# A change to a kernel

A Trainium2 kernel in raw Bass. Each change is traced through the code before it is run; then its result is given, and at the end why.

## The inputs

From the reference program:

~~~python
kernel_name = 'mk_prb_d1_jaxref_r8_6924f2'
~~~

The reference program's inputs, by name, type and shape:

~~~text
L0_attn_hidden_states: float32 [2, 1024, 512]
L0_attn_Wq: float32 [4096, 512]
L0_attn_Wkr: float32 [512, 512]
L0_attn_Wdk: float32 [512, 512]
L0_attn_Wupk: float32 [512, 512]
L0_attn_Wupv: float32 [1024, 512]
L0_attn_Wo: float32 [512, 4096]
L0_ffn_W_gate: float16 [1792, 512]
L0_ffn_W_up: float16 [1792, 512]
L0_ffn_W_down: float16 [512, 1792]
~~~

## The kernel

This version passes the check below. Parts that the changes do not touch are left out, as marked.

~~~python
import itertools
from contextlib import ExitStack
import concourse.bass as bass
from concourse import mybir
F32 = mybir.dt.float32
F32R = mybir.dt.float32r
F16 = mybir.dt.float16
BF16 = mybir.dt.bfloat16
ACT = mybir.ActivationFunctionType
ALU = mybir.AluOpType
AX = mybir.AxisListType
HI, LO = 0, 1
PASSES = ((HI, HI), (HI, LO), (LO, HI))
P = 128
B, S, D = 2, 1024, 512
HEADS, KVH, DH = 32, 8, 128
GRP = HEADS // KVH
HALF = DH // 2
RH = 32
KC = D // P
C = 512
CC = C // P
M = 1792
MB = M // P
TB = S // P
CHUNK = 512
CT = CHUNK // P
CHUNKS = B * S // CHUNK
FFW = 3 * C
EPS = 1e-5
MASKED = -1e30
RING = 4
G_XT = 0
G_CT = G_XT + KC
G_KR = G_CT + CC
G_KN = G_KR + KVH // 2
G_V = G_KN + KVH // 2
GROUPS = G_V + 2 * CT
STORED = range(G_KR, GROUPS)
TURNS = KVH // 2
SPLITS = GROUPS - TURNS
def split_no(n):
    return n + 1 if n < G_KR else n + 1 - TURNS
def stores_upto(slot, n):
    return sum(4 if m < G_V else 1 for m in STORED if m % RING == slot and m <= n)
UNITS = B * KVH * TB
BATCH = KVH * TB
EARLY = 2
AHEAD = 4
SPLIT_BLOCKS = 8
KB = 1024
SHORT = 6 * P
def unit_kv(n):
    return n // TB
ORDER = (3, 2, 1, 0, 4, 6, 5, 7)
def unit_block(n):
    return ORDER[n % TB]
def key_blocks(n):
    return unit_block(n) + 1
def first_key_block(n):
    return sum(key_blocks(m) for m in range(n))
def query_of(n, j):
    return n // AHEAD * AHEAD + j
def score_parts(W):
    return 1 if W <= 512 else 2
PLACES = (("S", 0, 0.0), ("W", 0, 0.15), ("S", 1, 0.2), ("S", 2, 0.3), ("S", 3, 0.7), ("Q", 0, 1.0))
LAG = 3
OPENING = [("Q", 0, 0), ("Q", 1, 0), ("Q", 2, 0), ("S", 0, 0), ("Q", 3, 0), ("S", 0, 1), ("Q", 4, 0),
           ("S", 0, 2), ("Q", 5, 0), ("S", 0, 3)]
def product_order(units):
    out = []
    for k in range(units + 2):
        blocks = key_blocks(k - 1) if 1 <= k <= units else 0
        tiles = []
        for j in range(blocks + LAG):
            tiles += [("T", k - 1, j)] * (j < blocks)
            tiles += [("PV", k - 1, j - LAG)] * (LAG <= j)
        tiles = tiles[:2 * blocks]
        first_pv = min(LAG, blocks)
        step = [(i + 0.5, 1, e) for i, e in enumerate(tiles)]
        for order, (kind, j, place) in enumerate(PLACES):
            n = k + {"S": 0, "Q": AHEAD, "W": -2}[kind]
            if kind == "Q" and k < EARLY:
                continue
            if 0 <= n < units:
                at = place * len(tiles) if k >= EARLY else 0.0
                if kind == "W":
                    at = min(at, first_pv + 0.4)
                step.append((at, 2 if at >= len(tiles) else 0, order, (kind, n, j)))
        step = [e[-1] for e in sorted(step, key=lambda e: (e[0], e[1], e[2] if len(e) > 3 else 0))]
        if k == 0:
            step = OPENING
        out += step
    return out
PRODUCTS = product_order(UNITS)
def is_last(kind, n, j):
    return kind == "PV" and j == key_blocks(n) - 1
URGENT = {"T": 0, "PV": 0, "W": 0, "NORM": 0, "INV": 1, "QL": 1, "EXP": 2, "S": 2, "Q": 3}
def followers(kind, n, j):
    cols = key_blocks(n) * P / 1000
    if kind == "S":
        return [("dve", "S", n, j, 1.04 * cols + 0.08, 0.1), ("act", "EXP", n, j, 0.98 * cols + 0.15, 0.2),
                ("dve", "INV", n, j, 0.12, 0.06), ("pool", "NORM", n, j, 1.83 * cols + 0.03, 0.05)]
    if kind == "Q":
        return [("dve", "Q", n, j, 1.97, 0.05), ("pool", "Q", n, j, 1.1, 0.1),
                ("act", "QL", n, j, 0.55, 0.1), ("pool", "QL", n, j, 1.1, 0.1)]
    if kind == "W":
        return [("dve", "W", n, j, 0.61, 0.1)]
    if kind == "T" or is_last(kind, n, j):
        return [("act", kind, n, j, 0.53, 0.08), ("dve", kind, n, j, 0.61, 0.1)]
    return []
def product_needs(kind, n, j, tiles):
    if kind == "Q":
        return [("dve", "Q", n - 1, 0)] if n >= AHEAD else []
    if kind == "W":
        return [("dve", "PV", n, key_blocks(n) - 1)]
    if kind == "S":
        head = n * GRP + j - 2
        return [("pool", "QL", query_of(n, j), 0)] + ([("dve", "S", head // GRP, head % GRP)] if head >= 0 else [])
    if kind == "T":
        return [("pool", "NORM", n, GRP - 1)] + [("dve", "T", *t) for t in tiles[-2:-1]]
    return [("dve", "T", n, j)] + ([("dve", "W", n - 1, 0)] if j == 0 and n else [])
def product_cost(kind, n, j):
    if kind == "S":
        return max(3 * key_blocks(n) * P * 0.00045, 0.33)
    return {"Q": 2.72, "T": 0.44, "PV": 0.72, "W": 2.72}[kind]
def orders():
    engines = ("act", "dve", "pool")
    ready = {e: [] for e in engines}
    busy = dict.fromkeys(engines, False)
    done, taken, tiles = {}, {e: [] for e in engines}, []
    pe_free, at, calendar, serial = 0.0, 0, [(0.0, 0, "pe", None)], itertools.count(1)
    def note(t, what, item):
        heapq_push(calendar, (t, next(serial), what, item))
    while calendar:
        now, _, what, item = calendar.pop(0)
        if what == "ready":
            ready[item[0][0]].append((URGENT[item[0][1]], now, next(serial), item))
        elif what == "free":
            busy[item] = False
        elif what == "done":
            done[item[0][:4]] = now
            if item[1:]:
                note(now + 0.08, "ready", item[1:])
        while at < len(PRODUCTS) and pe_free <= now + 1e-9:
            event = PRODUCTS[at]
            needs = product_needs(*event, tiles)
            if any(d not in done for d in needs):
                break
            begin = max([pe_free] + [done[d] + 0.1 for d in needs])
            if begin > now + 1e-9:
                note(begin, "pe", None)
                break
            at += 1
            if event[0] == "T":
                tiles.append(event[1:])
            pe_free = begin + product_cost(*event)
            note(pe_free, "pe", None)
            chain = followers(*event)
            if chain:
                note(pe_free + 0.2, "ready", chain)
        for e in engines:
            if ready[e] and not busy[e]:
                chain = min(ready[e])[-1]
                ready[e].remove(min(ready[e]))
                busy[e] = True
                taken[e].append(chain[0][1:4])
                note(now + chain[0][4], "free", e)
                note(now + chain[0][4] + chain[0][5], "done", chain)
    return taken
def heapq_push(calendar, entry):
    calendar.append(entry)
    calendar.sort(key=lambda x: x[:2])
ORDERS = orders()
def wait(engine, signal, count):
    if count > 0:
        engine.wait_ge(signal, count)
def program(nc, a, scr, out):
    with ExitStack() as ctx:
        edge = -(-nc.sbuf_base // 64) * 64
        def sb(name, offset, shape, dt=F32):
            return nc.alloc_sbuf_tensor_at(name, shape, dt, offset=edge + offset)
        def sem(name):
            return ctx.enter_context(nc.semaphore(name))
# ... lines 185 to 187 left out
        var_eps = sb("var_eps", 640, [P, CT])
        power = sb("power", 672, [P, CT])
        rstd = sb("rstd", 704, [P, CT])
        nmax = sb("nmax", 736, [P, 8])
        seen = sb("seen", 768, [P, 8])
        rsum = sb("rsum", 800, [P, 8])
        rinv = sb("rinv", 832, [P, 8])
        mask = sb("mask", 1 * KB, [P, S], BF16)
        w_raw = ff_out = sb("w_raw", 3 * KB, [P, 4, 512])
        w_raw2 = sb("w_raw2", 11 * KB, [P, 4, 512])
        stage = sb("stage", 19 * KB, [P, RING, 2, 512], F32R)
        xT = sb("xT1", 35 * KB, [P, 2, KC, CHUNK], F32R)
        ff_w = sb("ff_w", 51 * KB, [P, 2, FFW], F32R)
        silu = sb("silu", 63 * KB, [P, 512])
        h32 = sb("h32", 65 * KB, [P, 512])
        ff_raw = sb("ff_raw", 67 * KB, [P, 2, FFW], F16)
        hT = sb("hT", 73 * KB, [P, 2, 2, 512], F32R)
        pT = sb("pT", 3 * KB, [P, 4, 2, 512], F32R)
        oT = sb("oT", 19 * KB, [P, 2, 512], F32R)
        prob = [sb("short_prob", 23 * KB, [P, GRP, SHORT]), sb("long_prob", 35 * KB, [P, GRP, S])]
        acc = sb("acc", 51 * KB, [P, TB, D])
        late_qT = sb("late_qT", 67 * KB, [P, GRP, 2, 512], F32R)
        wkr = sb("wkr", 83 * KB, [P, 2, KC, 512], F32R)
        x_in = sb("x_in", 99 * KB, [P, CT, D])
        xn = sb("xn", 107 * KB, [P, CT, D])
        wdk = sb("wdk", 115 * KB, [P, 2, KC, C], F32R)
        wupk = sb("wupk", 131 * KB, [P, 2, CC, 512], F32R)
        cT = sb("cT", 147 * KB, [P, 2, CC, CHUNK], F32R)
        wupv = sb("wupv", 163 * KB, [P, 2, 2, CC, 512], F32R)
        k_cos = sb("k_cos", 195 * KB, [P, 2, 512])
        k_sin = sb("k_sin", 199 * KB, [P, 2, 512])
        ktab = sb("ktab", 203 * KB, [P, 2, 512])
        first_raw = sb("first_raw", 73 * KB, [P, 4, 512])
        late_raw = sb("late_raw", 51 * KB, [P, 4, 512])
        x2T = sb("xT2", 83 * KB, [P, 2, 2, KC, CHUNK], F32R)
        kT = [sb(f"kT{e}", (115 + 72 * e) * KB, [P, 2, S], F32R) for e in range(2)]
        qtab = sb("qtab", 123 * KB, [P, 2, S])
        v_sb = [sb(f"v_sb{e}", (131 + 68 * e) * KB, [P, 2, TB, DH], F32R) for e in range(2)]
        wq = sb("wq", 139 * KB, [P, 2, 2, KC, DH], F32R)
        wo_a = sb("wo_a", 163 * KB, [P, 2, 2, 2, D], F32R)
        wo_b = sb("wo_b", 179 * KB, [P, 2, 2, D], F32R)
        q_cos = sb("q_cos", 195 * KB, [P, 512])
        q_sin = sb("q_sin", 197 * KB, [P, 512])
        opening_wq = kT[1][:].rearrange("p m (x k d) -> p m x k d", x=2, k=KC)
        qT = [sb("early_qT", 147 * KB, [P, GRP, 2, 512], F32R), late_qT]
        with ExitStack() as banks:
            ring = [banks.enter_context(nc.psum_tensor(f"ring{i}", [P, 512], F32)) for i in range(RING)]
            down = [banks.enter_context(nc.psum_tensor(f"down{i}", [P, 512], F32)) for i in range(CT)]
        with ExitStack() as banks:
            qb, ob, ptb0, ptb1 = (banks.enter_context(nc.psum_tensor(x, [P, 512], F32))
                                  for x in ("qb", "ob", "ptb0", "ptb1"))
            scores = [banks.enter_context(nc.psum_tensor(f"scores{i}", [P, 1024], F32)) for i in range(2)]
        ptb = [ptb0, ptb1]
        first_qb = (qb, ob, ptb0, ptb1)
        ident_ready = sem("ident_ready")
        w_loaded = [sem(f"w_loaded{i}") for i in range(5)]
        x_half = [sem(f"x_half{h}") for h in range(2)]
        w_hi = sem("w_hi")
        w_split = sem("w_split")
        wk_hi = sem("wk_hi")
# ... lines 248 to 293 left out
        q_split = sem("q_split")
# ... lines 295 to 303 left out
        oT_hi = sem("oT_hi")
        o_split = sem("o_split")
# ... lines 306 to 310 left out
        pieces = [(0, raw[0][:, k], wdk[:, HI, k], wdk[:, LO, k]) for k in range(KC)]
        pieces += [(3 + v, raw[3 + v][:], wupv[:, HI, v], wupv[:, LO, v]) for v in range(2)]
        key_pieces = [(1, raw[1][:], wkr[:, HI], wkr[:, LO]), (2, raw[2][:], wupk[:, HI], wupk[:, LO])]
        GE = B * KVH
        def load_wq(sp, m):
            ge, h = m // TB, m % GRP
            if m >= 2:
                sp.wait_ge(q_done, m - 1 if m >= AHEAD + 2 else m - AHEAD + 1)
            sp.dma_start(wq[:, m % 2].bitcast(F32).rearrange("p x k d -> p (x k d)"),
                         scr["w"][ge % KVH * 4 + h // 2, :, h % 2].rearrange("p x d -> p (x d)"))\
                .then_inc(wq_loaded[m % 2], 16)
        def load_k(sp, ge):
            if ge >= 2:
                sp.wait_ge(s_done, (ge - 1) * TB * GRP)
            for x in range(S // CHUNK):
                sp.dma_start(kT[ge % 2][:, :, x * CHUNK:(x + 1) * CHUNK].bitcast(F32),
                             scr["k"][ge % KVH, :, ge // KVH * 2 + x]).then_inc(k_loaded[ge % 2], 16)
        def load_v(sp, ge):
            if ge >= 2:
                sp.wait_ge(o_done, (ge - 1) * TB)
            sp.dma_start(v_sb[ge % 2][:].bitcast(F32),
                         scr["v"][ge % KVH // 4, :, :, ge // KVH * TB:ge // KVH * TB + TB,
                                  ge % 4 * DH:ge % 4 * DH + DH]).then_inc(v_loaded[ge % 2], 16)
        def load_wo_a(sp, ge):
            if ge >= 2:
                sp.wait_ge(w_done, (ge - 1) * TB)
            sp.dma_start(wo_a[:, ge % 2].bitcast(F32).rearrange("p h x d -> p (h x d)"),
                         scr["w"][ge % KVH * 4 + 2].rearrange("p h x d -> p (h x d)"))\
                .then_inc(wo_a_loaded[ge % 2], 16)
        def load_wo_b(sp, ge):
            if ge:
                sp.wait_ge(wo_b_used, ge)
            sp.dma_start(wo_b[:].bitcast(F32).rearrange("p h x d -> p (h x d)"),
                         scr["w"][ge % KVH * 4 + 3].rearrange("p h x d -> p (h x d)"))\
                .then_inc(wo_b_loaded, 16)
        def load_queries_x(sp, b, x):
            if b:
                sp.wait_ge(q_done, b * BATCH - TB + x * AHEAD + AHEAD)
            sp.dma_start(x2T[:, x].bitcast(F32).rearrange("p a k s -> p (a k s)"),
                         scr["xT"][b * 2 + x].rearrange("p a k s -> p (a k s)")).then_inc(x_ready[x], 16)
        def load_acc(sp, b, i):
            sp.dma_start(acc[:, i], scr["ffn"][b * TB + i]).then_inc(acc_ready[i], 16)
        def store_out(sp, b, n):
            sp.wait_ge(acc_done, (b + 1) * BATCH - TB + n + 1)
            sp.dma_start(out[b, :, unit_block(n)], acc[:, unit_block(n)]).then_inc(out_stored, 16)
        def query_bank(n):
            if n < AHEAD + EARLY:
                return first_qb[n % AHEAD]
            return qb
        def turning(n):
            if 0 < n < AHEAD:
                return prob[1][:, n, 0:512], prob[1][:, n, 512:1024]
            return q_cos[:], q_sin[:]
        def early_x(sp):
            sp.wait_ge(emptied, (CHUNKS - 1) * GROUPS + G_KN)
            sp.wait_ge(xT_stored, 16 * 2)
            load_queries_x(sp, 0, 0)
        def early_keys(sp):
            sp.wait_ge(emptied, (CHUNKS - 1) * GROUPS + G_KR)
            for s in range(RING):
                sp.wait_ge(stored[s], 16 * stores_upto(s, GROUPS) * 2)
            load_k(sp, 0)
            sp.dma_start(qtab[:], a["qtab"]).then_inc(tab2, 16)
        def early_rest(sp, m):
            if m == 2:
# ... lines 376 to 378 left out
                load_v(sp, 0)
            elif m == 3:
                load_wq(sp, 0)
                load_wq(sp, 1)
            elif m == 4:
                load_wo_a(sp, 0)
            elif m in (5, 6):
                sp.dma_start(x2T[:, 1, m - 5].bitcast(F32).rearrange("p k s -> p (k s)"),
                             scr["xT"][1, :, m - 5].rearrange("p k s -> p (k s)")).then_inc(opening_loaded, 16)
            elif m == MB - 1:
                for h in range(2):
                    sp.dma_start(opening_wq[:, h].bitcast(F32).rearrange("p x k d -> p (x k d)"),
                                 scr["w"][1, :, h].rearrange("p x d -> p (x d)")).then_inc(opening_loaded, 16)
                load_wo_b(sp, 0)
        def begin_heads(sp):
# ... lines 394 to 398 left out
            sp.sem_inc(x_ready[1], 16)
            for m in range(AHEAD, AHEAD + 2):
                load_wq(sp, m)
            sp.wait_ge(down_done, CHUNKS * MB)
# ... lines 403 to 405 left out
            load_v(sp, 1)
            sp.wait_ge(q_done, AHEAD)
            load_k(sp, 1)
        def keys_sync(sp):
            def load_x(c):
                wait(sp, xn_ready, c * CT)
                sp.dma_start(x_in[:], a["x"][c]).then_inc(x_loaded, 16)
            def load_tab(c):
                wait(sp, emptied, (c - 1) * GROUPS + G_KN)
                sp.dma_start(ktab[:], a["ktab"][c]).then_inc(tab_loaded, 16)
            def load_ff(c, m, o):
                wait(sp, down_cast, c * MB + m - 1)
                sp.dma_start(ff_raw[:, o], a["ffw"][m]).then_inc(ff_loaded[o], 16)
            def fetch_w(c, u):
                wait(sp, w_kept_lo, c * SPLIT_BLOCKS + u - 1)
                sp.dma_start(w_raw2[:, u % 2 * 2:u % 2 * 2 + 2], a["wqo"][c * SPLIT_BLOCKS + u])\
                    .then_inc(w_fetched[u % 2], 16)
            def keep_w(c, u):
                wait(sp, w_kept_lo, c * SPLIT_BLOCKS + u + 1)
                sp.dma_start(scr["w"][c * SPLIT_BLOCKS + u].rearrange("p h x d -> p (h x d)"),
                             stage[:, u % 2 * 2:u % 2 * 2 + 2].bitcast(F32)
                             .rearrange("p h x d -> p (h x d)")).then_inc(w_kept[u % 2], 16)
            def chunk(c, last=False):
                wait(sp, emptied, c * GROUPS + G_CT)
                sp.dma_start(scr["xT"][c].rearrange("p a k s -> p (a k s)"),
                             xT[:].bitcast(F32).rearrange("p a k s -> p (a k s)")).then_inc(xT_stored, 16)
                load_ff(c, 0, 0)
                load_ff(c, 1, 1)
                if last:
                    early_keys(sp)
                else:
                    load_x(c + 1)
                for n in STORED:
                    s = n % RING
                    if n == G_KN:
                        early_x(sp) if last else load_tab(c + 1)
                    if n == G_V + 6:
                        load_ff(c, 2, 0)
                    if n < G_KN:
                        wait(sp, k_split, c * TURNS + n - G_KR + 1)
                    else:
                        wait(sp, emptied, c * GROUPS + n + 1)
                    if n < G_V:
                        for q in range(4):
                            if n < G_KN:
                                head, row = 2 * (n - G_KR) + q % 2, q // 2 * HALF
                            else:
                                head, row = 2 * (n - G_KN) + q // 2, q % 2 * HALF + RH
                            sp.dma_start(scr["k"][head, row:row + RH, c], stage[q * RH:(q + 1) * RH, s].bitcast(F32))\
                                .then_inc(stored[s], 16)
                    else:
                        t, v = (n - G_V) // 2, (n - G_V) % 2
                        sp.dma_start(scr["v"][v, :, :, c * CT + t], stage[:, s].bitcast(F32)).then_inc(stored[s], 16)
                wait(sp, w_split, len(pieces))
                wait(sp, wk_split, len(key_pieces))
                wait(sp, ff_stored, c * 16)
                sp.dma_start(ff_out[:], a["x"][c]).then_inc(res_loaded, 16)
                for m in range(2, MB + 1):
                    if 2 < m < MB:
                        load_ff(c, m, m % 2)
                    u = m - 7
                    if 0 <= u:
                        keep_w(c, u)
                    if -2 <= u < SPLIT_BLOCKS - 2:
                        fetch_w(c, u + 2)
                    if last:
                        early_rest(sp, m)
# ... lines 473 to 489 left out
        def keys_gpsimd(pool):
            nc.gpsimd.memset(power[:], -0.5).then_inc(ident_ready, 1)
            nc.gpsimd.memset(ident[:], 0.0).then_inc(ident_ready, 1)
            wait(pool, ident_ready, 2)
# ... lines 494 to 496 left out
            def rstd_of(c):
                for h in range(2):
                    wait(pool, ln_step, c * 4 + 2 * h + 2)
                    nc.gpsimd.tensor_tensor(rstd[:, 2 * h:2 * h + 2], var_eps[:, 2 * h:2 * h + 2],
                                            power[:, 2 * h:2 * h + 2], ALU.pow).then_inc(rstd_ready, 1)
            def turn(c):
                for i in range(TURNS):
                    kc, ks = k_cos[:, i % 2], k_sin[:, i % 2]
                    wait(pool, emptied, c * GROUPS + G_KR + i + 1)
                    nc.gpsimd.tensor_tensor(kc, kc, ks, ALU.add).then_inc(k_turned, 1)
            rstd_of(0)
# ... lines 508 to 511 left out
            for n, (_, src, hi, lo) in enumerate(key_pieces):
                wait(pool, wk_hi, n + 1)
                nc.gpsimd.tensor_tensor(lo, src, hi.bitcast(F32), ALU.subtract).then_inc(wk_split, 1)
            for c in range(CHUNKS):
                turn(c)
                if c + 1 < CHUNKS:
                    rstd_of(c + 1)
        def keys_scalar(act):
            def split_weights(some, done):
                for loaded, src, hi, _ in some:
                    wait(act, w_loaded[loaded], 16)
                    nc.scalar.activation(hi, src, ACT.Copy).then_inc(done, 1)
            def cast_gate_up(c, m, o):
                wait(act, ff_loaded[o], (c * MB + m + (2 - o)) * 8)
                wait(act, up_done, c * MB + m - 1)
                nc.scalar.activation(ff_w[:, o, 0:2 * C], ff_raw[:, o, 0:2 * C], ACT.Copy)\
                    .then_inc(gate_up_cast, 1)
            def cast_down(c, m, o):
                wait(act, down_done, c * MB + m - 1)
                nc.scalar.activation(ff_w[:, o, 2 * C:], ff_raw[:, o, 2 * C:], ACT.Copy)\
                    .then_inc(down_cast, 1)
            def gate(c, m, o):
                wait(act, gate_done, c * MB + m + 1)
                wait(act, h_ready, c * MB + m)
                nc.scalar.activation(silu[:], ring[o][:], ACT.Silu).then_inc(silu_ready, 1)
                wait(act, h_ready, c * MB + m + 1)
                wait(act, down_done, c * MB + m - 1)
                nc.scalar.activation(hT[:, o, HI], h32[:], ACT.Copy).then_inc(h_hi, 1)
            def keep_hi(c, u2, p):
                wait(act, w_fetched[p], c * (8 * SPLIT_BLOCKS) + u2 * 16 + 16)
                wait(act, w_kept[p], c * (8 * SPLIT_BLOCKS) + u2 * 16)
                for s in (2 * p, 2 * p + 1):
                    wait(act, stored[s], (c + 1) * (16 * stores_upto(s, GROUPS)))
                nc.scalar.activation(stage[:, 2 * p:2 * p + 2, HI], w_raw2[:, 2 * p:2 * p + 2], ACT.Copy)\
                    .then_inc(w_kept_hi, 1)
            def chunk(c):
                for n in range(G_XT, GROUPS):
                    if c == 0:
                        if n < G_CT:
                            split_weights(pieces[n:n + 1], w_hi)
                        elif n in (G_CT, G_CT + 1):
                            split_weights(key_pieces[n - G_CT:n - G_CT + 1], wk_hi)
                        elif n in (G_KR, G_KR + 1):
                            split_weights(pieces[KC + n - G_KR:KC + n - G_KR + 1], w_hi)
                    if n == G_CT + 2 and c:
                        store_ff(c - 1)
                    if n == G_V:
                        cast_gate_up(c, 0, 0)
                    if n == G_V + 2:
                        cast_gate_up(c, 1, 1)
                    if n == G_V + 4:
                        cast_down(c, 0, 0)
                    if n >= G_KR:
                        s = n % RING
                        if n < G_KR + RING:
                            wait(act, w_kept[s // 2], c * (8 * SPLIT_BLOCKS))
                        wait(act, stored[s], c * (16 * stores_upto(s, GROUPS)) + 16 * stores_upto(s, n - 1))
                    if G_KR <= n < G_KN:
                        wait(act, k_turned, c * TURNS + n - G_KR + 1)
                        nc.scalar.activation(stage[:, s, HI], k_cos[:, (n - G_KR) % 2], ACT.Copy).then_inc(k_hi, 1)
                        continue
                    wait(act, group_done, c * GROUPS + n + 1)
                    if n < G_CT:
                        if n == 0:
                            wait(act, xT_stored, c * 16)
                        dst = xT[:, HI, n - G_XT]
                    elif n < G_KR:
                        dst = cT[:, HI, n - G_CT]
                    else:
                        dst = stage[:, s, HI]
                    nc.scalar.activation(dst, ring[n % RING][:], ACT.Copy).then_inc(hi_ready, 1)
                for m2 in range(0, 2):
                    for o in range(2):
                        gate(c, m2 * 2 + o, o)
                        cast_gate_up(c, m2 * 2 + (o + 2), o)
                        cast_down(c, m2 * 2 + (o + 1), 1 - o)
                for u2 in range(0, SPLIT_BLOCKS // 2):
                    for o in range(2):
                        gate(c, u2 * 2 + (o + 4), o)
                        cast_gate_up(c, u2 * 2 + (o + 6), o)
                        cast_down(c, u2 * 2 + (o + 5), 1 - o)
                        keep_hi(c, u2, o)
                gate(c, MB - 2, 0)
                cast_down(c, MB - 1, 1)
                gate(c, MB - 1, 1)
            def store_ff(c):
                wait(act, ff_copied, c * CT + CT)
                act.dma_start(scr["ffn"][c * CT:c * CT + CT].rearrange("t p d -> p t d"), ff_out[:])\
                    .then_inc(ff_stored, 16)
# ... lines 601 to 603 left out
        def keys_vector(dve):
            def split_weights(ns):
                for n in ns:
                    _, src, hi, lo = pieces[n]
                    wait(dve, w_hi, n + 1)
                    nc.vector.tensor_tensor(lo, src, hi.bitcast(F32), ALU.subtract).then_inc(w_split, 1)
            def split_lo(c, n, hi, lo):
                wait(dve, hi_ready, c * SPLITS + split_no(n))
                nc.vector.tensor_tensor(lo, ring[n % RING][:], hi.bitcast(F32), ALU.subtract)\
                    .then_inc(emptied, 1)
            def hidden(c, m, o):
                wait(dve, up_done, c * MB + m + 1)
                wait(dve, silu_ready, c * MB + m + 1)
                wait(dve, h_split, c * MB + m)
                nc.vector.tensor_tensor(h32[:], ring[2 + o][:], silu[:], ALU.mult).then_inc(h_ready, 1)
                wait(dve, h_hi, c * MB + m + 1)
                nc.vector.tensor_tensor(hT[:, o, LO], h32[:], hT[:, o, HI].bitcast(F32), ALU.subtract)\
                    .then_inc(h_split, 1)
            def norm_stats(c, t):
                nc.vector.bn_stats(stats[:, t], x_in[:, t])
            def norm_means(c, h):
                dve.drain()
                for t in (2 * h, 2 * h + 1):
                    ins = nc.vector.bn_aggr(mv[:, t], stats[:, t])
                ins.then_inc(ln_step, 1)
                wait(dve, ln_step, c * 4 + 2 * h + 1)
                nc.vector.tensor_scalar(var_eps[:, 2 * h:2 * h + 2], mv[:, 2 * h:2 * h + 2, 1], EPS, None, ALU.add)\
                    .then_inc(ln_step, 1)
            def normalise(c, h):
                wait(dve, rstd_ready, c * 2 + h + 1)
                for t in (2 * h, 2 * h + 1):
                    nc.vector.tensor_scalar(xn[:, t], x_in[:, t], mv[:, t, 0:1], rstd[:, t:t + 1],
                                            ALU.subtract, ALU.mult).then_inc(xn_ready, 1)
            def first_norm():
                for h in range(2):
                    wait(dve, x_half[h], 16)
                    for t in (2 * h, 2 * h + 1):
                        norm_stats(0, t)
                    norm_means(0, h)
                for h in range(2):
                    normalise(0, h)
            def next_norm(c, n):
                if n < CT:
                    if n == 0:
                        wait(dve, x_loaded, c * 16)
                    norm_stats(c, n)
                elif n < CT + 2:
                    norm_means(c, n - CT)
                else:
                    if n == CT + 2:
                        wait(dve, group_done, c * GROUPS - GROUPS + G_CT)
                    normalise(c, n - CT - 2)
            def projections(c):
                for n in range(G_XT, GROUPS):
                    if c == 0 and n in (G_KR, G_KR + 1):
                        split_weights((KC + n - G_KR,))
                    elif c and n == G_CT:
                        finish_ffn(c - 1)
                    if G_KR <= n < G_KN:
                        turn_keys(c, n - G_KR)
                        if n > G_KR:
                            keys_lo(c, n - G_KR - 1)
                        continue
                    dst = xT[:, :, n - G_XT] if n < G_CT else cT[:, :, n - G_CT] if n < G_KR else stage[:, n % RING]
                    split_lo(c, n, dst[:, HI], dst[:, LO])
                    if c == 0 and n < G_CT:
                        split_weights((n - G_XT,))
                    if n == G_KN:
                        keys_lo(c, TURNS - 1)
                    if n >= G_V and c + 1 < CHUNKS:
                        next_norm(c + 1, n - G_V)
            def turn_keys(c, i):
                bank, kc, ks = ring[(G_KR + i) % RING], k_cos[:, i % 2], k_sin[:, i % 2]
                if i == 0:
                    wait(dve, tab_loaded, c * 16 + 16)
                wait(dve, group_done, c * GROUPS + G_KR + i + 1)
                wait(dve, k_split, c * TURNS + i - 1)
                nc.vector.tensor_tensor(ks[0:HALF], bank[HALF:P], ktab[HALF:P, 1], ALU.mult)
                nc.vector.tensor_tensor(ks[HALF:P], bank[0:HALF], ktab[0:HALF, 1], ALU.mult)
                nc.vector.tensor_tensor(kc, bank[:], ktab[:, 0], ALU.mult).then_inc(emptied, 1)
            def keys_lo(c, i):
                s = (G_KR + i) % RING
                wait(dve, k_hi, c * TURNS + i + 1)
                nc.vector.tensor_tensor(stage[:, s, LO], k_cos[:, i % 2], stage[:, s, HI].bitcast(F32),
                                        ALU.subtract).then_inc(k_split, 1)
            def keep_lo(c, m, p):
                wait(dve, w_kept_hi, c * SPLIT_BLOCKS + m + 1)
                nc.vector.tensor_tensor(stage[:, 2 * p:2 * p + 2, LO], w_raw2[:, 2 * p:2 * p + 2],
                                        stage[:, 2 * p:2 * p + 2, HI].bitcast(F32), ALU.subtract)\
                    .then_inc(w_kept_lo, 1)
            def ffn(c):
                for m2 in range(0, 2):
                    for o in range(2):
                        hidden(c, m2 * 2 + o, o)
                for u2 in range(0, SPLIT_BLOCKS // 2):
                    for o in range(2):
                        hidden(c, u2 * 2 + (o + 4), o)
                        keep_lo(c, u2 * 2 + o, o)
                for m in range(MB - 2, MB):
                    hidden(c, m, m % 2)
            def finish_ffn(c):
                wait(dve, down_done, c * MB + MB)
                wait(dve, res_loaded, c * 16 + 16)
                for t in range(CT):
                    nc.vector.tensor_tensor(ff_out[:, t], down[t][:], ff_out[:, t], ALU.add)\
                        .then_inc(ff_copied, 1)
# ... lines 710 to 714 left out
        def keys_tensor(pe):
            def products(n, c, pairs, out=None):
                wait(pe, emptied, c * GROUPS + n + 1 - RING)
                for i, (l, r) in enumerate(pairs):
                    mm = nc.tensor.matmul(ring[n % RING][:], l, r, start=(i == 0), stop=(i == len(pairs) - 1))
                mm.then_inc(group_done, 1)
            def transposes(n, c, blocks):
                wait(pe, emptied, c * GROUPS + n + 1 - RING)
                for i, src in enumerate(blocks):
                    mm = nc.tensor.transpose(ring[n % RING][:, i * P:(i + 1) * P], src, ident[:])
                mm.then_inc(group_done, 1)
            def gate_up(c, m, o, first=False):
                wait(pe, gate_up_cast, c * MB + m + 1)
                wait(pe, h_ready, c * MB + m - 1)
                for side, done in ((0, gate_done), (1, up_done)):
                    if first:
                        wait(pe, emptied, c * GROUPS + GROUPS - RING + 2 * side + o + 1)
                    w = ff_w[:, o, side * C:(side + 1) * C]
                    for i in range(2 * KC):
                        mm = nc.tensor.matmul(ring[2 * side + o][:], w[:, (i // 2) * P:(i // 2 + 1) * P],
                                              xT[:, i % 2, i // 2], start=(i == 0), stop=(i == 2 * KC - 1))
                    mm.then_inc(done, 1)
            def project_down(c, m, o, first=False, last=False):
                wait(pe, down_cast, c * MB + m + 1)
                wait(pe, h_split, c * MB + m + 1)
                for t in range(CT):
                    for part in (HI, LO):
                        mm = nc.tensor.matmul(down[t][:], hT[:, o, part, t * P:(t + 1) * P],
                                              ff_w[:, o, 2 * C:3 * C],
                                              start=(first and part == HI), stop=(last and part == LO))
                mm.then_inc(down_done, 1)
            wait(pe, ident_ready, 3)
            for c in range(CHUNKS):
# ... lines 748 to 759 left out
                for m in range(CC):
                    wait(pe, emptied, c * GROUPS + G_CT + m + 1 - RING)
                    for k in range(KC):
                        if m == 0:
                            wait(pe, emptied, c * GROUPS + G_XT + k + 1)
                            wait(pe, w_split, k + 1)
                        for i, (w, x) in enumerate(PASSES):
# ... lines 767 to 771 left out
                for q in range(KVH // 2):
                    products(G_KR + q, c, [(wkr[:, w, k, q * P:(q + 1) * P], xT[:, x, k])
                                            for k in range(KC) for w, x in PASSES])
                wait(pe, emptied, c * GROUPS + G_KR)
                wait(pe, wk_split, 2)
                for q in range(KVH // 2):
                    products(G_KN + q, c, [(wupk[:, w, k, q * P:(q + 1) * P], cT[:, x, k])
                                            for k in range(CC) for w, x in PASSES])
                wait(pe, w_split, len(pieces))
                for t in range(CT):
                    for v in range(2):
# ... lines 783 to 794 left out
        def heads_sync(sp):
            for k in range(GE * TB):
# ... lines 797 to 800 left out
                if n == 1 and ge:
                    load_wo_b(sp, ge)
                    if ge < GE - 1:
                        load_wo_a(sp, ge + 1)
                if k + AHEAD + 2 < GE * TB:
                    load_wq(sp, k + AHEAD + 2)
                if n == 0 and 0 < ge < GE - 1:
                    load_v(sp, ge + 1)
# ... lines 809 to 821 left out
        def heads_gpsimd(pool):
            for kind, n, h in ORDERS["pool"]:
                if kind == "NORM":
                    hd, W = n * GRP + h, key_blocks(n) * P
                    pool.wait_ge(inv_ready, hd + 1)
                    nc.gpsimd.tensor_tensor(prob[n % 2][:, h, 0:W], prob[n % 2][:, h, 0:W],
                                            rinv[:, hd % 8:hd % 8 + 1].broadcast_to([P, W]), ALU.mult)\
                        .then_inc(normed, 1)
                elif kind == "Q":
                    pool.wait_ge(q_read, n + 1)
                    qc, qs = turning(n)
                    nc.gpsimd.tensor_tensor(qc, qc, qs, ALU.add).then_inc(q_turned, 1)
                elif kind == "QL":
                    pool.wait_ge(q_hi, n + 1)
                    q = qT[n // AHEAD % 2][:, n % GRP]
                    nc.gpsimd.tensor_tensor(q[:, LO], turning(n)[0], q[:, HI].bitcast(F32), ALU.subtract)\
                        .then_inc(q_split, 1)
        def heads_scalar(act):
            for kind, n, j in ORDERS["act"]:
                if kind == "EXP":
                    hd, W = n * GRP + j, key_blocks(n) * P
                    act.wait_ge(max_ready, hd + 1)
                    if hd > 7:
                        act.wait_ge(inv_ready, hd - 7)
                    nc.scalar.activation(prob[n % 2][:, j, 0:W], prob[n % 2][:, j, 0:W], ACT.Exp,
                                         bias=nmax[:, hd % 8:hd % 8 + 1], scale=-1.0,
                                         accum_out=rsum[:, hd % 8:hd % 8 + 1]).then_inc(exp_done, 1)
                elif kind == "QL":
                    act.wait_ge(q_turned, n + 1)
                    nc.scalar.activation(qT[n // AHEAD % 2][:, n % GRP, HI], turning(n)[0], ACT.Copy)\
                        .then_inc(q_hi, 1)
                elif kind == "T":
                    t = first_key_block(n) + j
                    if t == 0:
                        act.wait_ge(ff_stored, 16 * CHUNKS)
                        act.wait_ge(w_kept_lo, SPLIT_BLOCKS * CHUNKS)
                        for p in range(2):
                            act.wait_ge(w_kept[p], 8 * SPLIT_BLOCKS * CHUNKS)
                    act.wait_ge(t_done, t + 1)
                    nc.scalar.activation(pT[:, t % 4, HI], ptb[t % 2][:], ACT.Copy).then_inc(pT_hi, 1)
                elif is_last(kind, n, j):
                    act.wait_ge(o_done, n + 1)
                    nc.scalar.activation(oT[:, HI], ob[:], ACT.Copy).then_inc(oT_hi, 1)
        def heads_vector(dve):
            dve.wait_ge(tab2, 16)
            dve.wait_ge(const, 2)
            for kind, n, j in ORDERS["dve"]:
                if kind == "S":
                    hd, W = n * GRP + j, key_blocks(n) * P
                    if hd == 0:
                        for p in range(2):
                            dve.wait_ge(w_kept[p], 8 * SPLIT_BLOCKS * CHUNKS)
                        for x in range(RING):
                            dve.wait_ge(stored[x], 16 * stores_upto(x, GROUPS) * CHUNKS)
                        dve.wait_ge(xT_stored, 16 * CHUNKS)
                    dve.wait_ge(s_done, hd + 1)
                    if hd > 7:
                        dve.wait_ge(exp_done, hd - 7)
                    nc.vector.memset(seen[:, hd % 8:hd % 8 + 1], 0.0)
                    parts = score_parts(W)
                    nc.vector.tensor_tensor_reduce(
                        prob[n % 2][:, j, 0:W].rearrange("p (a c) -> p a c", a=parts),
                        scores[hd % 2][:, 0:parts * 512].rearrange("p (a c) -> p a c", a=parts)[:, :, 0:W // parts],
                        mask[:, S - W:].rearrange("p (a c) -> p a c", a=parts), -1.0, 3e38, ALU.add, ALU.min,
                        nmax[:, hd % 8:hd % 8 + 1]).then_inc(max_ready, 1)
                elif kind == "Q":
                    x = n // AHEAD % 2 * CHUNK
                    cos, sin = (qtab[:, i, x:x + CHUNK] for i in range(2))
                    dve.wait_ge(q_done, n + 1)
                    if n >= AHEAD:
                        dve.wait_ge(q_split, 1 if n == AHEAD else n)
                    elif n == 1:
                        dve.wait_ge(xT_stored, 16 * CHUNKS)
                    bank = query_bank(n)
                    qc, qs = turning(n)
                    nc.vector.tensor_tensor(qs[0:HALF], bank[HALF:P], sin[HALF:P], ALU.mult)
                    nc.vector.tensor_tensor(qs[HALF:P], bank[0:HALF], sin[0:HALF], ALU.mult)
                    nc.vector.tensor_tensor(qc, bank[:], cos, ALU.mult).then_inc(q_read, 1)
                elif kind == "T":
                    t = first_key_block(n) + j
                    dve.wait_ge(pT_hi, t + 1)
                    nc.vector.tensor_tensor(pT[:, t % 4, LO], ptb[t % 2][:], pT[:, t % 4, HI].bitcast(F32),
                                            ALU.subtract).then_inc(pT_split, 1)
                elif is_last(kind, n, j):
                    dve.wait_ge(oT_hi, n + 1)
                    nc.vector.tensor_tensor(oT[:, LO], ob[:], oT[:, HI].bitcast(F32), ALU.subtract)\
                        .then_inc(o_split, 1)
                elif kind == "W":
                    i_b = unit_block(n)
                    if n % BATCH < TB:
                        dve.wait_ge(acc_ready[i_b], (n // BATCH + 1) * 16)
                    dve.wait_ge(w_done, n + 1)
                    nc.vector.tensor_tensor(acc[:, i_b], ob[:], acc[:, i_b], ALU.add)\
                        .then_inc(acc_done, 1)
                elif kind == "INV":
                    hd = n * GRP + j
                    dve.wait_ge(exp_done, hd + 1)
                    if hd > 7:
                        dve.wait_ge(normed, hd - 7)
                    nc.vector.reciprocal(rinv[:, hd % 8:hd % 8 + 1], rsum[:, hd % 8:hd % 8 + 1])\
                        .then_inc(inv_ready, 1)
        def heads_tensor(pe):
            for kind, n, j in PRODUCTS:
                e, i = unit_kv(n), unit_block(n)
                if kind == "Q":
                    x = n // AHEAD % 2
                    if n % BATCH in (0, AHEAD):
                        pe.wait_ge(x_ready[x], (n // BATCH + 1) * 16)
                    w_q = wq[:, n % 2]
                    if n in (2, 3):
                        w_q = opening_wq[:, n - 2]
                        pe.wait_ge(opening_loaded, 64)
                    else:
                        pe.wait_ge(wq_loaded[n % 2], n // 2 * 16 + 16)
                    if n >= AHEAD:
                        pe.wait_ge(q_read, n if n >= AHEAD + EARLY else n - AHEAD + 1)
                    bank = query_bank(n)
                    for k in range(KC):
                        for m, (w, p) in enumerate(PASSES):
                            mm = nc.tensor.matmul(bank[:], w_q[:, w, k], x2T[:, x, p, k],
                                                  start=(k == 0 and m == 0),
                                                  stop=(k == KC - 1 and m == len(PASSES) - 1))
                    mm.then_inc(q_done, 1)
                elif kind == "S":
# ... lines 946 to 948 left out
                    if n % AHEAD == 0:
                        pe.wait_ge(q_split, query_of(n, j) + 1)
                    if hd == 0:
                        pe.wait_ge(ff_copied, CHUNKS * CT)
# ... lines 953 to 957 left out
                    for x, y in PASSES:
                        for c in range(parts):
                            mm = nc.tensor.matmul(sc[:, c * 512:c * 512 + cols],
                                                  q[:, x, i % AHEAD * P:i % AHEAD * P + P],
                                                  kT[e % 2][:, y, c * cols:(c + 1) * cols],
                                                  start=(x == HI and y == HI), stop=(x == LO))
                    mm.then_inc(s_done, 1)
                elif kind == "T":
                    t = first_key_block(n) + j
                    if j == 0:
# ... lines 968 to 973 left out
                    mm.then_inc(t_done, 1)
                elif kind == "PV":
                    t = first_key_block(n) + j
                    if t == 0:
                        pe.wait_ge(q_read, AHEAD + EARLY)
                    if j == 0:
                        if n:
                            pe.wait_ge(acc_done, n)
                        if n % TB == 0:
                            pe.wait_ge(v_loaded[e % 2], e // 2 * 16 + 16)
                    pe.wait_ge(pT_split, t + 1)
                    for x, y in PASSES:
                        mm = nc.tensor.matmul(ob[:], v_sb[e % 2][:, x, j], pT[:, t % 4, y],
                                              start=(j == 0 and (x, y) == (HI, HI)),
                                              stop=(is_last(kind, n, j) and x == LO))
                    if is_last(kind, n, j):
                        mm.then_inc(o_done, 1)
                elif kind == "W":
                    pe.wait_ge(o_split, n + 1)
                    heads = (2, 3, 0, 1) if n % TB == TB - 1 else (0, 1, 2, 3)
                    for h in heads:
                        if n % TB == 0 and h == 0:
                            pe.wait_ge(wo_a_loaded[e % 2], e // 2 * 16 + 16)
                        if n % TB == 0 and h == 2:
                            pe.wait_ge(wo_b_loaded, (e + 1) * 16)
                        w = wo_a[:, e % 2, h] if h < 2 else wo_b[:, h - 2]
                        for m, (x, y) in enumerate(PASSES):
                            mm = nc.tensor.matmul(ob[:], oT[:, x, h * P:(h + 1) * P], w[:, y],
                                                  start=(h == heads[0] and m == 0),
                                                  stop=(h == heads[-1] and m == len(PASSES) - 1))
                        if n % TB == TB - 1 and h == 3:
                            mm.then_inc(wo_b_used, 1)
                    mm.then_inc(w_done, 1)
        block = ctx.enter_context(nc.Block())
        @block.sync
        def _(sp):
            keys_sync(sp)
            heads_sync(sp)
        @block.gpsimd
        def _(pool):
            keys_gpsimd(pool)
            heads_gpsimd(pool)
        @block.scalar
        def _(act):
            keys_scalar(act)
            heads_scalar(act)
        @block.vector
        def _(dve):
            keys_vector(dve)
            heads_vector(dve)
        @block.tensor
        def _(pe):
            keys_tensor(pe)
            heads_tensor(pe)
def build(nc, a, out):
    scr = {
        "xT": nc.dram_tensor("xT_parts", [CHUNKS, P, 2, KC, CHUNK], F32, kind="Internal").ap(),
        "w": nc.dram_tensor("w_parts", [4 * KVH, P, 2, 2, 512], F32, kind="Internal").ap(),
        "k": nc.dram_tensor("k_parts", [KVH, P, CHUNKS, 2, CHUNK], F32, kind="Internal").ap(),
        "v": nc.dram_tensor("v_parts", [2, P, 2, B * TB, 4 * DH], F32, kind="Internal").ap(),
        "ffn": nc.dram_tensor("ffn_out", [B * TB, P, D], F32, kind="Internal").ap(),
    }
    program(nc, a, scr, out)
def kernel(L0_attn_hidden_states, L0_attn_Wq, L0_attn_Wkr, L0_attn_Wdk, L0_attn_Wupk, L0_attn_Wupv,
# ... lines 1038 to 1044 left out
    def by_partition(wt, cols):
        k, n = wt.shape
        return wt.reshape(k // P, P, n // cols, cols).transpose(2, 1, 0, 3)
# ... lines 1048 to 1056 left out
    arrays = {
# ... lines 1058 to 1064 left out
        "ktab": np.tile(np.stack([np.concatenate([cosK] * 4), np.concatenate([sinK, sinK, -sinK, -sinK])], 1)
# ... lines 1066 to 1070 left out
    a = {k: nc.dram_tensor(f"in_{k}", v.shape, mybir.dt.from_np(v.dtype), kind="ExternalInput").ap()
         for k, v in arrays.items()}
    out = nc.dram_tensor("out", [B, P, TB, D], F32, kind="ExternalOutput").ap()
# ... lines 1074 to 1077 left out
~~~

## The check

Each version is built for the chip and then run in the instruction-level simulator with its race detector on. The run must end, and the outputs must be finite and agree with the reference within bounds. A version can fail by a data race, a semaphore race, a deadlock, NaN or inf, wrong values, a read of memory that it has not written, or a refusal by the build. The simulator fills memory that was never written with NaN and refuses most reads of bytes that still belong to an earlier tile.

## Change 1, to the kernel above

~~~diff
--- before.py
+++ after.py
@@ -84,8 +84,10 @@
                 continue
             if 0 <= n < units:
                 at = place * len(tiles) if k >= EARLY else 0.0
+                if kind == "S" and k >= UNITS - AHEAD:
+                    at *= 0.7
                 if kind == "W":
-                    at = min(at, first_pv + 0.4)
+                    at = min(at, first_pv + 0.4) if k < units else 0.0
                 step.append((at, 2 if at >= len(tiles) else 0, order, (kind, n, j)))
         step = [e[-1] for e in sorted(step, key=lambda e: (e[0], e[1], e[2] if len(e) > 3 else 0))]
         if k == 0:
@@ -353,6 +355,8 @@
         def store_out(sp, b, n):
             sp.wait_ge(acc_done, (b + 1) * BATCH - TB + n + 1)
             sp.dma_start(out[b, :, unit_block(n)], acc[:, unit_block(n)]).then_inc(out_stored, 16)
+        def out_parts(n):
+            return (slice(0, 512),) if n < UNITS - 1 else (slice(256, 512), slice(0, 256))
         def query_bank(n):
             if n < AHEAD + EARLY:
                 return first_qb[n % AHEAD]
@@ -861,7 +865,8 @@
                     nc.scalar.activation(pT[:, t % 4, HI], ptb[t % 2][:], ACT.Copy).then_inc(pT_hi, 1)
                 elif is_last(kind, n, j):
                     act.wait_ge(o_done, n + 1)
-                    nc.scalar.activation(oT[:, HI], ob[:], ACT.Copy).then_inc(oT_hi, 1)
+                    for c in out_parts(n):
+                        nc.scalar.activation(oT[:, HI, c], ob[:, c], ACT.Copy).then_inc(oT_hi, 1)
         def heads_vector(dve):
             dve.wait_ge(tab2, 16)
             dve.wait_ge(const, 2)
@@ -903,9 +908,10 @@
                     nc.vector.tensor_tensor(pT[:, t % 4, LO], ptb[t % 2][:], pT[:, t % 4, HI].bitcast(F32),
                                             ALU.subtract).then_inc(pT_split, 1)
                 elif is_last(kind, n, j):
-                    dve.wait_ge(oT_hi, n + 1)
-                    nc.vector.tensor_tensor(oT[:, LO], ob[:], oT[:, HI].bitcast(F32), ALU.subtract)\
-                        .then_inc(o_split, 1)
+                    for x, c in enumerate(out_parts(n)):
+                        dve.wait_ge(oT_hi, n + 1 + x)
+                        nc.vector.tensor_tensor(oT[:, LO, c], ob[:, c], oT[:, HI, c].bitcast(F32), ALU.subtract)\
+                            .then_inc(o_split, 1)
                 elif kind == "W":
                     i_b = unit_block(n)
                     if n % BATCH < TB:
@@ -992,6 +998,8 @@
                     pe.wait_ge(o_split, n + 1)
                     heads = (2, 3, 0, 1) if n % TB == TB - 1 else (0, 1, 2, 3)
                     for h in heads:
+                        if n == UNITS - 1 and h == 0:
+                            pe.wait_ge(o_split, n + 2)
                         if n % TB == 0 and h == 0:
                             pe.wait_ge(wo_a_loaded[e % 2], e // 2 * 16 + 16)
                         if n % TB == 0 and h == 2:
~~~

### Trace

1. The hunks, in order.
 - `product_order`: for k >= UNITS - AHEAD = 124, S places are scaled by 0.7. W is placed at 0.0 when k >= units = 128. This touches PE order and, through `orders()`, the act, dve and pool orders.
 - `out_parts(n)`: a new helper. It gives one slice for n < 127, and `slice(256, 512), slice(0, 256)` for n = 127.
 - `heads_scalar`, last PV: the copy of `ob` to `oT[:, HI]` is done per slice, each incrementing `oT_hi`.
 - `heads_vector`, last PV: the subtraction is done per slice, waiting `oT_hi` n+1+x and incrementing `o_split` each time.
 - `heads_tensor`, W: for n = 127, an extra wait for `o_split` n+2 before h == 0.

2. W placement. UNITS = 2*8*8 = 128. At k = 128, W has n = 126 and the tiles belong to unit 127. `ORDER[7]` = 7 gives 8 key blocks and 16 tiles. The old place was min(0.15*16, 3.4) = 2.4; the new one is 0.0, ahead of T(127,0) at 0.5. Does W(126) still follow PV(126, last)? That product is in step k = 127, so it does. PV(127,0) still comes after W(126), and its wait `pe.wait_ge(acc_done, n)` with n = 127 is met by the dve W of unit 126. At k = 129 there are no tiles, so at was already 0. Closed.

3. S placement. For k = 127 the tiles belong to unit 126, whose block is 5, giving 6 blocks and 12 tiles. S goes from 0, 2.4, 3.6, 8.4 to 0, 1.68, 2.52, 5.88. W(125) is at min(1.8, 3.4) = 1.8, so S(127,1) at 1.68 now comes before W(125).
 Can this form a cycle? S(127,1) is hd 509. Its dve reduce waits `exp_done` hd-7 = 502, meaning EXP of head 501, in unit 125. T(125) ran in step 126 and `product_needs` puts NORM(125,3) ahead of it, so the heads of unit 125 were exponentiated, inverted and normed. None of that depends on W(125).
 Does the dve write `prob[1]` too early? It waits `s_done` 510. PE issues S(127) after every T(125), and the Trainium skill states that matmuls complete in program order, so the reads of `prob[1]` by T(125) are finished. Closed. The first waits of the S branch are left out and are not relied on.

4. The calendar in `orders()`. Chains keep one entry per unit: for unit 127 the act list holds one last-PV entry and so does the dve list. The two slices are run inside that one entry. No model entry is missing, and PE waiting at the head of `PRODUCTS` does not stop the other engines. Closed.

5. Semaphore counts of the split.
 - Units 0 to 126 give `oT_hi` = 127 and `o_split` = 127.
 - Unit 127 on act: slice 256:512 brings `oT_hi` to 128, and slice 0:256 brings it to 129.
 - Dve waits 128, subtracts columns 256:512, `o_split` 128; it waits 129, subtracts columns 0:256, `o_split` 129.
 - PE: `pe.wait_ge(o_split, n + 1)` is 128, and before h == 0 it is 129.
 All counts are reachable. If PE stops at 129, dve needs nothing from PE to get there. No deadlock.

6. Does PE read `oT` only after it is written? 127 % 8 = 7, so `heads = (2, 3, 0, 1)`. Head 2 reads `oT[:, x, 256:384]` and head 3 reads 384:512. Both are covered by `oT_hi` 128 and `o_split` 128. Heads 0 and 1 read 0:256 after 129. The stationary operand is correctly guarded. Shapes [P,256] are legal for ScalarE and VectorE reading PSUM and writing SBUF; the dve operation has only one PSUM input.

7. Where does PE write? The line is
 `mm = nc.tensor.matmul(ob[:], oT[:, x, h * P:(h + 1) * P], w[:, y], start=(h == heads[0] and m == 0), ...)`.
 The output is the whole of `ob`, all 512 columns, for every head. This is the same bank that holds the PV result being evacuated. For h = 2, m = 0, start is true and columns 0:512 are overwritten.
 Question: are the reads of `ob[:, 0:256]` finished by then? There are two:
 - act: `nc.scalar.activation(oT[:, HI, c], ob[:, c], ACT.Copy)` with c = 0:256, signalled by `oT_hi` 129.
 - dve: `nc.vector.tensor_tensor(oT[:, LO, c], ob[:, c], ...)` with c = 0:256, signalled by `o_split` 129.
 PE has waited only for `o_split` >= 128. That value is posted by the first dve subtraction, over columns 256:512, which itself waited only for `oT_hi` 128. Neither second-slice read is behind that count. Dve's second subtraction comes after the one that posts 128, so that read can still be to come or running when PE is released.

8. Could another PE wait before head 2 cover it? In the W branch the `wo_a_loaded` and `wo_b_loaded` waits apply only for n % TB == 0. The new wait sits at h == 0, after six matmuls (heads 2 and 3, three passes each) have gone into `ob`. Nothing else stands between `o_split` 128 and the start matmul. In the baseline, the single `o_split` n+1 was posted after the whole bank had been read by both engines; that protection is what the split removes. The race is therefore unclosed.
 The data could be harmed as well: columns 0:256 of the PV result can be replaced by partial W sums before dve forms the low part, and possibly before act copies the high part.

9. A second place in the same bank. After `oT_hi` 128, dve reads `ob[:, 256:512]` while act, with no wait between its two copies, reads `ob[:, 0:256]`. The Trainium skill, on the PSUM page, says two different engines on one bank and quadrant collide even for two reads of disjoint columns. That is another unordered pair in bank `ob`, reached slightly earlier in time. Whether the detector reports read against read is not shown, but it falls in the same class.

10. Remaining places. The final acc update waits `w_done` 128, unaffected. `store_out` is textually unchanged. `oT` reuse by act at unit 127 is behind `o_done` 128, which is behind `acc_done` 127 and hence W(126). These close.

11. Weighing. The reordering and the counts hold. The fault is in unit 127: W heads 2 and 3 overwrite all of `ob` behind `o_split` 128, while dve's read (and act's) of `ob[:, 0:256]` is ordered only by 129. It holds on every schedule, and the act/dve overlap in the same bank adds a bank conflict. Wrong values could follow, but the race detector should meet the unordered PSUM accesses first. The forecast is a data race on `ob`.

Verdict before the run: it fails with a data race (chance of passing: 3 in 100).

### Result

The version failed with a data race.

~~~text
PsumBankConflict: PSUM bank conflict (core 0): DVE READ(ob) and the earlier Activation READ(ob) both use PSUM bank 1, partitions 0-31, and nothing orders them: the earlier instruction is Activation instruction #1709 and engine DVE is only synchronized with Activation instructions through #1708.
Prior Instruction I-6943 : ACT Activation out=[dt.float32r@oT_70_set:[[1024, 128], [1, 256]]] in=[dt.float32@ob_set:[[512, 128], [1, 256]], 0, 1, 0] func=ActivationFunctionType.Copy  update:S[oT_hi]++1
Current Instruction I-13634 : DVE TensorTensor wait:S[oT_hi]>=128 out=[dt.float32r@oT_70_set+768:[[1024, 128], [1, 256]]] in=[dt.float32@ob_set+256:[[512, 128], [1, 256]], dt.float32@oT_70_set+256:[[1024, 128], [1, 256]]] op=AluOpType.subtract  update:S[o_split]++1
~~~

## Trying a fix

Step 9 found this pair: Activation #1709 (I-6943) reads `ob[:, 0:256]`; DVE's I-13634 reads from `ob_set+256` behind `oT_hi` >= 128, which covers only #1708. Repair must order those reads and also move unit 127's W output off `ob`, closing step 7's hidden write race.

~~~diff
--- before.py
+++ after.py
@@ -356,4 +356,6 @@
             sp.wait_ge(acc_done, (b + 1) * BATCH - TB + n + 1)
             sp.dma_start(out[b, :, unit_block(n)], acc[:, unit_block(n)]).then_inc(out_stored, 16)
+        def out_bank(n):
+            return ob if n < UNITS - 1 else qb
         def out_parts(n):
             return (slice(0, 512),) if n < UNITS - 1 else (slice(256, 512), slice(0, 256))
@@ -866,5 +868,7 @@
                 elif is_last(kind, n, j):
                     act.wait_ge(o_done, n + 1)
-                    for c in out_parts(n):
+                    for x, c in enumerate(out_parts(n)):
+                        if x:
+                            act.wait_ge(o_split, n + x)
                         nc.scalar.activation(oT[:, HI, c], ob[:, c], ACT.Copy).then_inc(oT_hi, 1)
         def heads_vector(dve):
@@ -918,5 +922,5 @@
                         dve.wait_ge(acc_ready[i_b], (n // BATCH + 1) * 16)
                     dve.wait_ge(w_done, n + 1)
-                    nc.vector.tensor_tensor(acc[:, i_b], ob[:], acc[:, i_b], ALU.add)\
+                    nc.vector.tensor_tensor(acc[:, i_b], out_bank(n)[:], acc[:, i_b], ALU.add)\
                         .then_inc(acc_done, 1)
                 elif kind == "INV":
@@ -1007,5 +1011,5 @@
                         w = wo_a[:, e % 2, h] if h < 2 else wo_b[:, h - 2]
                         for m, (x, y) in enumerate(PASSES):
-                            mm = nc.tensor.matmul(ob[:], oT[:, x, h * P:(h + 1) * P], w[:, y],
+                            mm = nc.tensor.matmul(out_bank(n)[:], oT[:, x, h * P:(h + 1) * P], w[:, y],
                                                   start=(h == heads[0] and m == 0),
                                                   stop=(h == heads[-1] and m == len(PASSES) - 1))
~~~

Counts alternate: `oT_hi` 128, `o_split` 128, `oT_hi` 129, `o_split` 129, so no two engines share `ob` and no wait is circular. W(127) accumulates in `qb`, and its DVE reader follows. The last `qb` read, Q(127), precedes `q_split` 128, on which PE waits at S(124,3). Left-out lines or a fault in the reordered tail are the small remaining risk. Chance of passing: 92 in 100.

The patched version passed the check.

The run confirms that no two engines meet unordered in `ob` once the slices alternate and W(127) accumulates in `qb`; the patched version was not run on a chip. It cures the fault and keeps both slices and TensorE's start on heads 2 and 3 behind `o_split` 128. It gives up the overlap of ScalarE's second copy with VectorE's first subtraction. The move to `qb` was not tested alone. "Must" was too strong for that move: by the code, a wait for `o_split` 129 before head 2 would also close the overwrite, but it would give up the early start on heads 2 and 3.

## Why change 1 failed

The deciding rule is on the Trainium skill's PSUM page: two engines' accesses to one bank and quadrant need an order, whatever the addresses, reads against reads included. Before the change one copy of all of `ob` stood ahead of VectorE's only wait, and `o_split` followed a subtraction of the whole bank, so TensorE too came after every read.

On a chip the result can be harmed: by that page's measurements, overlapping ScalarE and VectorE reads of one bank and quadrant raise `PSUM_COLLISION` and mostly return wrong data. This kernel on a chip: not run.

The trace in hindsight. The forecast was right. Step 9 decided it, with the exact pair and rule. Its doubt, "Whether the detector reports read against read is not shown", is settled: it does. Step 11 led with the TensorE overwrite from steps 7 and 8 and treated the reported pair as an addition, although step 9 had placed it "slightly earlier in time". That overwrite is a second real fault by the code, but the failing run stopped before showing it, and no run had the alternating reads without the new bank. The patched version lacks it, since the `start` matmul of W(127) writes `qb`. Step 3 left the unprinted S waits aside, as it said; the patched version passed with the reordering of steps 2 and 3 in place.

To carry over. When an evacuation of one PSUM bank is split into column slices with a signal per slice, check every engine released by the first signal against the accesses to that bank still to come, reads against reads included. Check also whether a later matmul writes any part of that bank behind only the first slice's count.
